# A change to a kernel

A Trainium2 kernel in raw Bass. Each change is traced through the code before it is run; then its result is given, and at the end why.

## The inputs

From the reference program:

~~~python
kernel_name = 'mk_xattn_seq_d4_seqx_r4_80d237'
~~~

The reference program's inputs, by name, type and shape:

~~~text
x: float32 [4, 512, 512]
ctx_2048: float32 [4, 512, 512]
mask_Bx1xSxS2_ff0: float32 [4, 1, 512, 512]
mask_1x1xSxS2_fc1: float32 [1, 1, 512, 512]
mask_Bx1xSxS2_ff1: float32 [4, 1, 512, 512]
L0_xattn_Wq: float32 [512, 512]
L0_xattn_bq: float32 [512]
L0_xattn_Wk: float32 [512, 128]
L0_xattn_bk: float32 [128]
L0_xattn_Wv: float32 [512, 128]
L0_xattn_bv: float32 [128]
L0_xattn_Wo: float32 [512, 512]
L0_xattn_bo: float32 [512]
L0_xattn_gamma: float32 [512]
L0_xattn_beta: float32 [512]
L1_xattn_ln1_s: float32 [512]
L1_xattn_ln1_b: float32 [512]
L1_xattn_w_qkv: float32 [512, 1536]
L1_xattn_b_qkv: float32 [1536]
L1_xattn_w_ao: float32 [512, 512]
L1_xattn_b_ao: float32 [512]
L1_xattn_ln2_s: float32 [512]
L1_xattn_ln2_b: float32 [512]
L1_xattn_w_q: float32 [512, 512]
L1_xattn_b_q: float32 [512]
L1_xattn_w_kv: float32 [512, 1024]
L1_xattn_b_kv: float32 [1024]
L1_xattn_w_co: float32 [512, 512]
L1_xattn_b_co: float32 [512]
L1_xattn_ln3_s: float32 [512]
L1_xattn_ln3_b: float32 [512]
L1_xattn_w1: float32 [512, 2048]
L1_xattn_b1: float32 [2048]
L1_xattn_w2: float32 [2048, 512]
L1_xattn_b2: float32 [512]
L2_xattn_ln1_w: float32 [512]
L2_xattn_ln1_b: float32 [512]
L2_xattn_ln2_w: float32 [512]
L2_xattn_ln2_b: float32 [512]
L2_xattn_maa_x: float32 [512]
L2_xattn_maa_w1: float32 [512, 160]
L2_xattn_maa_w2: float32 [5, 32, 512]
L2_xattn_maa_stack: float32 [1, 5, 512]
L2_xattn_time_decay: float32 [512]
L2_xattn_td_w1: float32 [512, 64]
L2_xattn_td_w2: float32 [64, 512]
L2_xattn_u: float32 [32, 16, 1]
L2_xattn_Wr: float32 [512, 512]
L2_xattn_Wk: float32 [512, 512]
L2_xattn_Wv: float32 [512, 512]
L2_xattn_Wg: float32 [512, 512]
L2_xattn_Wo: float32 [512, 512]
L2_xattn_gn_w: float32 [512]
L2_xattn_gn_b: float32 [512]
L2_xattn_ffn_maa_k: float32 [512]
L2_xattn_ffn_maa_r: float32 [512]
L2_xattn_Wfk: float32 [512, 512]
L2_xattn_Wfr: float32 [512, 512]
L2_xattn_Wfv: float32 [512, 512]
L3_xattn_ln1_w: float32 [512]
L3_xattn_ln1_b: float32 [512]
L3_xattn_ln2_w: float32 [512]
L3_xattn_ln2_b: float32 [512]
L3_xattn_maa_x: float32 [512]
L3_xattn_maa_w1: float32 [512, 160]
L3_xattn_maa_w2: float32 [5, 32, 512]
L3_xattn_maa_stack: float32 [5, 512]
L3_xattn_time_decay: float32 [512]
L3_xattn_decay_w1: float32 [512, 64]
L3_xattn_decay_w2: float32 [64, 512]
L3_xattn_faaaa: float32 [32, 16]
L3_xattn_Wr: float32 [512, 512]
L3_xattn_Wk: float32 [512, 512]
L3_xattn_Wv: float32 [512, 512]
L3_xattn_Wg: float32 [512, 512]
L3_xattn_Wo: float32 [512, 512]
L3_xattn_gn_w: float32 [512]
L3_xattn_gn_b: float32 [512]
L3_xattn_ffn_maa_k: float32 [512]
L3_xattn_ffn_maa_r: float32 [512]
L3_xattn_ffn_Wk: float32 [512, 512]
L3_xattn_ffn_Wr: float32 [512, 512]
L3_xattn_ffn_Wv: float32 [512, 512]
~~~

## The kernel

This version passes the check below. Parts that the changes do not touch are left out, as marked.

~~~python
from contextlib import ExitStack
import concourse.bass as bass
from concourse import mybir
F32 = mybir.dt.float32
F32R = mybir.dt.float32r
ALU = mybir.AluOpType
ACT = mybir.ActivationFunctionType
AX = mybir.AxisListType
P = 128
B, L, H = 4, 512, 512
C = H // P
FFN = 4
WSLOTS = 3
RING = 3
RING0 = 4
OBANK = 7
LAG = 2
PSLOTS = LAG + 1
VECTORS = ['bq0', 'bk0', 'ln1_s', 'ln1_b', 'bq1', 'bk1', 'ln2_s', 'ln2_b', 'bq2', 'bk2', 'ln3_s', 'ln3_b',
           'b1_0', 'b1_1', 'b1_2', 'b1_3']
RWKV_VECTORS = ['ln1_w', 'ln1_b', 'ln2_w', 'ln2_b', 'maa_x', 'maa_k', 'maa_w', 'maa_v', 'maa_r', 'maa_g',
                'decay', 'u', 'gn_w', 'gn_b', 'ffn_k', 'ffn_r']
for _layer in (2, 3):
    VECTORS += [f'{n}_{_layer}' for n in RWKV_VECTORS]
COL = {n: C * k for k, n in enumerate(VECTORS)}
ROWS = {0: ['bv', 'bo', 'gamma', 'beta'], 1: ['bv', 'b_ao', 'bv2', 'b_co', 'b2']}
NROWS = 4
BLOCKS = ['kv0', 'q0', 'o0', 'q1', 'k1', 'v1', 'o1', 'k2', 'v2', 'q2', 'o2',
          'up_0', 'up_1', 'down_0', 'up_2', 'down_1', 'up_3', 'down_2', 'down_3']
for _layer in (2, 3):
    BLOCKS += [f'{n}_{_layer}' for n in ('small', 'k', 'r', 'v', 'g', 'o', 'fk', 'fr', 'fv')]
SMALL_MAA, SMALL_TD1, SMALL_TD2 = 0, C * 160, C * 224
HEADS = 8
HS = 16
BLOCK = 8
NB = L // BLOCK
class Signal:
    def __init__(self, sem, known):
        self.sem, self.count, self.known, self.marks = sem, 0, known, {}
    def reach(self, *label):
        self.count += 1
        assert label not in self.marks, label
        self.marks[label] = self.count
        return self.sem, 1
    def when(self, *label):
        return self.sem, (self.known[label] if self.known is not None else 1)
class Ring:
    def __init__(self, known):
        self.labels, self.known = [], known
    def take(self, *label):
        self.labels.append(label)
        n = len(self.labels) - 1
        return RING0 + n % RING, self.labels[n - RING] if n >= RING else None
    def bank(self, *label):
        return RING0 + (self.known[label] if self.known is not None else 0) % RING
SIGNALS = ['tile_ready', 'scores_ready', 'context_ready', 'mlp_ready', 'fresh_ready',
           'act_emptied', 'dve_emptied', 'exp_done', 'act_done', 'scores_taken', 'dve_done', 'inverse_done',
           'pool_done', 'normalised']
LOADS = ['x_in', 'xT_in', 'ctx_in', 'rows_in', 'mask0_in', 'mask1_in', 'mask2_in', 's0_in', 'mixers_in', 'stack0', 'stack1', 'x_stored']
def build(nc, a, known, samples=B):
    base = -(-nc.sbuf_base // 32) * 32
    top = nc.sbuf_usable_end
    def place(name, shape, offset, dt=F32):
        n = 1
        for s in shape[1:]:
            n *= s
        assert base + offset + 4 * n <= top, (name, offset + 4 * n)
        return nc.alloc_sbuf_tensor_at(name, shape, dt, offset=base + offset), offset + -(-4 * n // 32) * 32
    at = 0
    x, at = place('x', [P, C, H], at)
    ctxT, at = place('ctxT', [P, C, L], at)
    wring, at = place('wring', [P, WSLOTS, C * H], at)
    maskA, at = place('maskA', [P, C, L], at)
    maskB, at = place('maskB', [P, C, L], at)
    neg, at = place('neg', [P, C, L], at)
    khi0, _ = place('khi0', [P, L], at - 4 * C * L, F32R)
    klo0, _ = place('klo0', [P, L], at - 4 * (C - 1) * L, F32R)
    cols, at = place('cols', [P, C * len(VECTORS)], at)
    scaled, at = place('scaled', [P, 3 * C], at)
    ident, at = place('ident', [P, P], at)
    head_sum, at = place('head_sum', [P, P], at)
    centre, at = place('centre', [P, P], at)
    masks, at = place('masks', [P, 16], at)
    stats, at = place('stats', [P, C, 6], at)
    moments, at = place('moments', [P, C, 2], at)
    rstd, at = place('rstd', [P, C], at)
    varep, at = place('varep', [P, C], at)
    minus_half, at = place('minus_half', [P, 32], at)
    top_common = at
    rows, at = place('rows', [P, NROWS, H], at)
    srcT, at = place('srcT', [P, C, L], at)
    v1, at = place('v1', [P, C, H], at)
    v0, _ = place('v0', [P, C, 8, 32], at - 8192)
    oT, at = place('oT', [P, C, L], at)
    probs, at = place('probs', [P, PSLOTS, C, L], at)
    xn, _ = place('xn', [P, C, H], at - 4 * PSLOTS * C * L)
    pT, at = place('pT', [P, 4, C, L], at)
    hidden, _ = place('hidden', [P, C, L], at - 4 * (4 + PSLOTS - 1) * C * L)
    hidden_hi, _ = place('hidden_hi', [P, 2, C, L], at - 4 * 4 * C * L, F32R)
    hidden_lo, _ = place('hidden_lo', [P, 2, C, L], at - 4 * 2 * C * L, F32R)
    mlp_w, _ = place('mlp_w', [P, 2, 2, C * H], at, F32R)
    qstack, at = place('qstack', [96, 2, 4, L], at, F32R)
    kstack, at = place('kstack', [96, 2, 4, L], at, F32R)
    split, at = place('split', [P, 2, L], at)
    hi, at = place('hi', [P, 4, L], at, F32R)
    lo, at = place('lo', [P, 4, L], at, F32R)
    row_max, at = place('row_max', [P, PSLOTS, C], at)
    row_sum, at = place('row_sum', [P, PSLOTS, C], at)
    row_inv, at = place('row_inv', [P, PSLOTS, C], at)
    at = top_common
    xa, at = place('xa', [P, C, L + 1], at)
    sx, at = place('sx', [P, C, L], at)
    mix, at = place('mix', [P, 4, C, L], at)
    xn2, _ = place('xn2', [P, C, H], at - 16 * C * L)
    low_z = at
    ffn_w, at = place('ffn_w', [P, 2, 2, C * H], at, F32R)
    low_act = at
    act_hi, at = place('act_hi', [P, 3, C, L], at, F32R)
    act_lo, _ = place('act_lo', [P, 4, C, L], low_z - 16 * C * L, F32R)
    zstack, over = place('zstack', [96, 5, L], low_z, F32R)
    tdh, over = place('tdh', [64, L], over)
    decay, over = place('decay', [P, C, L], low_z + 8 * C * H)
    kT, over = place('kT', [P, 2, L], over)
    rT, over = place('rT', [P, 2, L], over)
    assert over <= low_act
    z, over = place('z', [32, 2, L], low_act)
    pairs, over = place('pairs', [P, NB, 2, HS], low_act)
    other, over = place('other', [P, 4, 256], over)
    fresh, over = place('fresh', [P, NB, HS], over)
    assert over <= low_act + 8 * C * L
    mixers3, _ = place('mixers3', [96, 5 * H], at)
    w2, at = place('w2', [P, C, L // 2], at)
    w4, at = place('w4', [P, C, L // 4], at)
    w8, at = place('w8', [P, C, L // 8], at)
    vT, at = place('vT', [P, 2, L], at)
    mix_w3, over = place('mix_w3', [96, 5 * H], at, F32R)
    v_blocks, at = place('v_blocks', [P, C, 4, 2, 4, HS], at)
    k_tok, at = place('k_tok', [P, C, P], at)
    assert over <= at
    hvar, at = place('hvar', [P, C, HEADS], at)
    hroot, at = place('hroot', [P, C, HEADS], at)
    hinv, at = place('hinv', [P, C, HEADS], at)
    rk1, at = place('rk1', [P, L // 2], at)
    s0, at = place('s0', [P, C, HS], at)
    s0c, at = place('s0c', [P, C, HS], at)
    smean, at = place('smean', [P, C], at)
    mixers2, _ = place('mixers2', [96, 5 * H], low_z - 12 * C * L)
    mix_w2, over = place('mix_w2', [96, 5 * H], at, F32R)
    yT, at = place('yT', [P, L], at)
    sqT, at = place('sqT', [P, L], at)
    rstd_j, at = place('rstd_j', [P, C, HEADS, HS], at)
    gT, at = place('gT', [P, C, L], at)
# ... lines 153 to 158 left out
    yn, _ = place('yn', [P, C, L], top_common)
# ... lines 160 to 163 left out
    recT, _ = place('recT', [P, C, L], low_z - 16 * C * L)
    with ExitStack() as stack:
        ps = stack.enter_context(nc.psum_tensor('ps', [P, 8, 512], F32))
# ... lines 167 to 169 left out
        by_parity = [{n: stack.enter_context(nc.semaphore(f'{n}_{p}')) for n in SIGNALS + LOADS if n not in KEPT} for p in range(2)]
# ... lines 171 to 176 left out
        act_done, dve_done, pool_done = S['act_done'], S['dve_done'], S['pool_done']
        def col(name, c):
            return cols[:, COL[name] + c:COL[name] + c + 1]
        with nc.Block() as block:
            @block.sync
            def _(sp):
                sp.dma_start(cols[:, :], a['cols']).then_inc(setup_in, 16)
                sp.dma_start(ident[:, :], a['ident']).then_inc(setup_in, 16)
# ... lines 185 to 188 left out
        with nc.Block() as block:
            @block.gpsimd
            def _(pool):
# ... lines 192 to 196 left out
            def _(dve):
# ... lines 198 to 233 left out
        for l in (2, 3):
            SPLIT |= {f'{n}_{l}': (ffn_w, k) for k, n in enumerate(('o', 'fk', 'fr', 'fv'))}
# ... lines 236 to 246 left out
        def act_w(act, name, *first):
            buf, k = SPLIT[name]
            w_wait(act, name)
            if k >= 2:
                order = MLP_ORDER if buf is mlp_w else [f'{n}_{name[-1]}' for n in ('o', 'fk', 'fr', 'fv')]
# ... lines 252 to 266 left out
        def three(w, src):
            return ((w[0], src[0]), (w[1], src[0]), (w[0], src[1]))
        def to_T3(pe, tile, name, src, oc, fin, ready=None):
            for fc in range(C):
                if ready is not None:
                    ready(fc)
                for k, (w, x_) in enumerate(three(w_parts(name), src)):
                    m = nc.tensor.matmul(tile, w[:, fc * H + oc * P:fc * H + (oc + 1) * P], x_[:, fc, :],
                                         start=(fc == 0 and k == 0), stop=(fc == C - 1 and k == 2))
            m.then_inc(*fin)
        def to_N3(pe, tile, name, src, tc, fin=None, ready=None, begins=True, ends=True):
            for fc in range(C):
                if ready is not None:
                    ready(fc)
                for k, (w, x_) in enumerate(three(w_parts(name), src)):
                    m = nc.tensor.matmul(tile, x_[:, fc, tc * P:(tc + 1) * P], w[:, fc * H:(fc + 1) * H],
                                         start=(begins and fc == 0 and k == 0), stop=(ends and fc == C - 1 and k == 2))
            if fin is not None:
                m.then_inc(*fin)
            return m
        def to_T(pe, tile, w, src, oc, base_=0, fin=None, fcs=range(C), ready=None):
            for fc in fcs:
                if ready is not None:
                    ready(fc)
                m = nc.tensor.matmul(tile, w[:, base_ + fc * H + oc * P:base_ + fc * H + (oc + 1) * P],
                                     src[:, fc, :], start=(fc == 0), stop=(fc == C - 1))
            if C - 1 in fcs:
                m.then_inc(*fin)
        def to_N(pe, tile, w, src, tc, n=H, base_=0, fin=None, ready=None):
            for fc in range(C):
                if ready is not None:
                    ready(fc)
                m = nc.tensor.matmul(tile[:, 0:n], src[:, fc, tc * P:(tc + 1) * P],
                                     w[:, fc * H + base_:fc * H + base_ + n], start=(fc == 0), stop=(fc == C - 1))
            m.then_inc(*fin)
        def dve_stats(dve, tag, tc):
            nc.vector.bn_stats(stats[:, tc, :], x[:, tc, :]).then_inc(*dve_done.reach('stats', tag, tc))
            dve.wait_ge(*dve_done.when('stats', tag, tc))
            nc.vector.bn_aggr(moments[:, tc, :], stats[:, tc, :]).then_inc(*dve_done.reach('moments', tag, tc))
        def dve_normalise(dve, tag, tc, out):
            dve.wait_ge(*pool_done.when('rstd', tag, tc))
            nc.vector.tensor_scalar(out[:, tc, :], x[:, tc, :], moments[:, tc, 0:1], rstd[:, tc:tc + 1],
                                    ALU.subtract, ALU.mult).then_inc(*dve_done.reach('xn', tag, tc))
        def dve_norm(dve, tag, out, before, after=None):
            for tc in range(C + 1):
                if tc < C:
                    before(tc)
                    dve_stats(dve, tag, tc)
                if tc > 0:
                    dve_normalise(dve, tag, tc - 1, out)
                    if after is not None:
                        after(tc - 1)
        def pool_norm(pool, tag, eps, tiles=range(C)):
            for tc in tiles:
                pool.wait_ge(*dve_done.when('moments', tag, tc))
                nc.gpsimd.tensor_scalar(varep[:, tc:tc + 1], moments[:, tc, 1:2], 1.0, eps, ALU.mult, ALU.add)\
                    .then_inc(*pool_done.reach('varep', tag, tc))
# ... lines 324 to 340 stand in the diff
            for c in chunks:
                act.wait_ge(*tile_ready.when('lnT', tag, c))
                nc.scalar.activation(out[:, c, shift:shift + L], ps[:, ring.bank('lnT', tag, c), :], ACT.Identity,
                                     bias=col(bcol, c), scale=col(wcol, c)).then_inc(*act_emptied.reach('lnT', tag, c))
                if parts:
                    act.wait_ge(*act_emptied.when('lnT', tag, c))
                    nc.scalar.activation(hi[:, c, :], out[:, c, :], ACT.Copy).then_inc(*act_done.reach('srcT_hi', c))
        class Attention:
            def __init__(self, tag, hd, groups, vcols, vblk, voff, qblk, kblk, koff, src, oblk, bq, bk, scale, mask, rowbv, rowbo):
                self.tag, self.hd, self.groups, self.vcols = tag, hd, groups, vcols
                self.vblk, self.voff, self.qblk, self.kblk, self.koff = vblk, voff, qblk, kblk, koff
                self.src, self.oblk, self.bq, self.bk, self.scale, self.mask = src, oblk, bq, bk, scale, mask
                self.kt = 3 * hd
                self.rowbv, self.rowbo = rowbv, rowbo
                self.shared = groups == 8
                self.heads = 4 * groups
                self.owner = 'adad' if self.shared else 'aaaa'
            def qi(self, g):
                return g if self.shared else g % 2
            def ki(self, g):
                return 2 + g % 2
            def parts(self, kind, g):
                if kind == 'k' and self.shared:
                    return khi0[:, :], klo0[:, :]
                idx = self.qi(g) if kind == 'q' else self.ki(g)
                return hi[:, idx, :], lo[:, idx, :]
        cross_src = ctxT
        A0 = Attention(0, 16, 8, 128, 'kv0', 128, 'q0', 'kv0', 0, cross_src, 'o0', 0, 'bk0', 0.25, maskA, 0, 1)
        A1 = Attention(1, 32, 4, 512, 'v1', 0, 'q1', 'k1', 0, srcT, 'o1', 1, 'bk1', 32.0 ** -0.5, maskB, 0, 1)
        A2 = Attention(2, 32, 4, 512, 'v2', 0, 'q2', 'k2', 0, cross_src, 'o2', 2, 'bk2', 32.0 ** -0.5, maskA, 2, 3)
        def pe_q(pe, A, g, fcs=range(C), tile=None, ready=None):
            tile = take(pe, 'q', A.tag, g) if tile is None else tile
            to_T(pe, tile, weights(A.qblk), srcT, g, fcs=fcs, ready=ready, fin=tile_ready.reach('q', A.tag, g) if C - 1 in fcs else None)
            return tile
        def pe_k(pe, A, g, fcs=range(C), tile=None, ready=None):
            label = ('k', A.tag) if A.shared else ('k', A.tag, g)
            tile = take(pe, *label) if tile is None else tile
            to_T(pe, tile, weights(A.kblk), A.src, 0 if A.shared else g, base_=A.koff, fcs=fcs, ready=ready,
                 fin=tile_ready.reach(*label) if C - 1 in fcs else None)
            return tile
        def pe_values(pe, A, tiles=range(C)):
            w_wait(pe, A.vblk)
            for tc in tiles:
                to_N(pe, take(pe, 'v', A.tag, tc), weights(A.vblk), A.src, tc, n=A.vcols, base_=A.voff,
                     fin=tile_ready.reach('v', A.tag, tc))
        def pe_queries(pe, A, chunks=None):
            w_wait(pe, A.qblk)
            if A.tag == 0:
                pe.wait_ge(sems['xT_in'], 16)
            for g in (range(4 if A.shared else 2) if chunks is None else chunks):
                pe_q(pe, A, g, ready=(lambda fc: pe.wait_ge(*act_emptied.when('lnT', f'ln{A.tag}', fc))) if A.tag > 0 and g == 0 else None)
        def pe_attention(pe, A):
            t = A.tag
            if t == 0:
                w_wait(pe, A.kblk)
                pe.wait_ge(sems['ctx_in'], 16)
                pe_k(pe, A, 0)
                pe_queries(pe, A, (0,))
                pe_values(pe, A)
                pe_queries(pe, A, (1, 2, 3))
            if t == 1:
                pe_queries(pe, A, (0,))
                w_wait(pe, A.kblk)
                pe_k(pe, A, 0)
                pe_queries(pe, A, (1,))
                pe_k(pe, A, 1)
                pe_values(pe, A)
            if t == 2:
                pe_queries(pe, A)
                pe_values(pe, A, (2, 3))
            part = None
            for n in range(A.heads + LAG + 1):
                g, i = divmod(n, 4)
                m = n - LAG
# ... lines 415 to 420 stand in the diff
                    pair = (2 * half, 2 * half + 1)
                    if n < A.heads and not (A.shared and half == 1):
                        for qc in (range(C) if A.shared else pair):
                            if n >= 1:
                                if A.shared:
                                    pe.wait_ge(*S['scores_taken'].when(t, n - 1, qc))
                                else:
                                    pe.wait_ge(*dve_done.when('sm', t, n - 1, qc))
                            nc.tensor.matmul(ps[:, qc, :], qstack[0:A.kt, g % 2, i, qc * P:(qc + 1) * P],
                                             kstack[0:A.kt, g % 2, 0 if A.shared else i, :], start=True, stop=True)\
                                .then_inc(*S['scores_ready'].reach(t, n, qc))
                    for kc in pair:
                        if m >= 0 and mi == 0 and vg >= 0:
                            if kc == 0:
                                if first and vg > 0:
                                    pe.wait_ge(*act_done.when('context', t, (vg // 2 if A.shared else vg) - 1))
                                if vg == 0:
                                    for tc in range(C):
                                        pe.wait_ge(*dve_emptied.when('v', t, tc))
                            for h in range(4):
                                evac_wait(pe, ('pT', t, 4 * vg + h, kc))
                            for h in range(4):
                                lhs = v0[:, kc, vg, :] if A.shared else v1[:, kc, (4 * vg + h) * 32:(4 * vg + h + 1) * 32]
                                ins = nc.tensor.matmul(ps[32 * h:32 * h + 32, OBANK, :], lhs, pT[:, h, kc, :],
                                                       start=(kc == 0 and first), stop=(kc == C - 1 and final))
                            ins.then_inc(*S['context_ready'].reach(t, vg, kc))
                    if 0 <= m < A.heads:
                        for kc in pair:
                            tile = take(pe, 'pT', t, m, kc)
                            for qc in range(C):
                                if kc == 0:
                                    pe.wait_ge(*S['normalised'].when(t, m, qc))
                                ins = nc.tensor.transpose(tile[:, qc * P:(qc + 1) * P],
                                                          probs[:, m % PSLOTS, qc, kc * P:(kc + 1) * P], ident[:, :])
                            ins.then_inc(*tile_ready.reach('pT', t, m, kc))
                    if not A.shared and g + 2 < A.groups and i < 2:
                        part = (pe_q, pe_k)[i](pe, A, g + 2, fcs=(2 * half, 2 * half + 1), tile=None if half == 0 else part)
            w_wait(pe, A.oblk)
            for tc in range(C):
                to_N(pe, take(pe, 'out', t, tc), weights(A.oblk), oT, tc, fin=tile_ready.reach('out', t, tc),
                     ready=(lambda fc: pe.wait_ge(*act_done.when('context', t, fc))) if tc == 0 else None)
        stack_counts = {}
        def stack_total(A, g):
            return stack_counts[(A.tag, g)]
        totals = [0, 0]
        for A in (A0, A1, A2):
            for g in range(A.groups):
                totals[g % 2] += 16 * (15 if A.shared else 24)
                stack_counts[(A.tag, g)] = totals[g % 2]
        def sp_stack(sp, A, g, kinds='qk'):
            t, s = A.tag, sems[f'stack{g % 2}']
            def copy(out, in_):
                return sp.dma_start(out.bitcast(F32), in_.bitcast(F32))
            if g >= 2:
                sp.wait_ge(*S['scores_ready'].when(t, 4 * (g - 2) + 3, C - 1))
            elif t > 0:
                sp.wait_ge(*S['scores_ready'].when(t - 1, (31 if t == 1 else 15), C - 1))
# ... lines 478 to 517 left out
        def act_attention(act, A):
# ... lines 519 to 541 left out
            for n in range(A.heads + LAG + 1):
                g, i = divmod(n, 4)
                m = n - LAG
                if m >= 5 and (m - 1) % 4 == 0 and (not A.shared or (m // 4) % 2 == 0):
# ... lines 546 to 548 left out
                    nc.scalar.activation(oT[:, c, :], ps[:, OBANK, :], ACT.Copy).then_inc(*act_done.reach('context', t, c))
                for step in (('x0', 'e0', 'x1', 'e2', 'x2', 'x3') if A.shared else ('e0', 'e1', 'x0', 'x1', 'e2', 'e3', 'x2', 'x3', 's')):
# ... lines 551 to 558 left out
            nc.scalar.activation(oT[:, c, :], ps[:, OBANK, :], ACT.Copy).then_inc(*act_done.reach('context', t, c))
# ... lines 560 to 654 left out
                g, i = divmod(n - 1, 4)
                if not A.shared and g + 2 < A.groups:
                    if i == 1:
                        pool_split(pool, A, 'q', g + 2)
                    if i == 2:
                        pool_split(pool, A, 'k', g + 2)
                for qc in range(C):
                    pool.wait_ge(*S['inverse_done'].when(t, n - 1, qc // 2))
                    p = probs[:, (n - 1) % PSLOTS, qc, :]
                    nc.gpsimd.tensor_scalar(p, p, row_inv[:, (n - 1) % PSLOTS, qc:qc + 1], 1.0, ALU.mult, ALU.mult)\
                        .then_inc(*S['normalised'].reach(t, n - 1, qc))
        def pool_neg(pool, A):
            pool.wait_ge(sems[f'mask{A.tag}_in'], 16)
            if A.tag == 2:
                pool.wait_ge(*dve_done.when('sm', 1, 15, C - 1))
            ins = None
            for qc in range(C):
                ins = nc.gpsimd.tensor_scalar(neg[:, qc, :], A.mask[:, qc, :], -1.0, 10000.0, ALU.add, ALU.mult)
            ins.then_inc(*pool_done.reach('neg', A.tag))
        MIX_ROW = {'k': 0, 'w': 1, 'v': 2, 'r': 3, 'g': 4}
        MIX_AT = {'w': 3, 'k': 0, 'v': 1, 'r': 2, 'g': 3}
        HI_AT = {'xk2': 0, 'xr2': 1, 'gated': 2, 'kk': 2}
        def mix_wait(eng, l, name, c):
            eng.wait_ge(*(dve_done if c == C - 1 and name != 'g' else pool_done).when('mix', l, name, c))
        def pe_rwkv(pe, l):
            pe_norm_turn(pe, f'a{l}', xn2)
            w_wait(pe, f'small_{l}')
            small = weights(f'small_{l}')
            FIRST = {'k': 3, 'r': OBANK, 'v': 2}
            def mixer(part, fc):
                n0, rows_ = ((0, 128), (128, 32))[part]
                pe.wait_ge(*dve_done.when('xin', l, fc))
                m = nc.tensor.matmul(ps[0:rows_, part, :], small[:, SMALL_MAA + fc * 160 + n0:SMALL_MAA + fc * 160 + n0 + rows_],
                                     mix[:, 1, fc, :], start=(fc == 0), stop=(fc == C - 1))
                if fc == C - 1:
                    m.then_inc(*tile_ready.reach('z', l, part))
            def decay_in(fc, mixed):
                src = mix[:, MIX_AT['w'], fc, :] if mixed else xa[:, fc, 1:L + 1]
                if mixed:
                    pe.wait_ge(*dve_emptied.when('mix', l, 'w', fc))
                m = nc.tensor.matmul(ps[0:64, 2, :], small[:, SMALL_TD1 + fc * 64:SMALL_TD1 + (fc + 1) * 64], src,
                                     start=(fc == 0 and not mixed), stop=(fc == C - 1 and mixed))
                if fc == C - 1 and mixed:
                    m.then_inc(*tile_ready.reach('td', l))
            def mixing(name, c):
                f = MIX_ROW[name]
                if c == 0:
                    pe.wait_ge(*dve_done.when('z_lo', l, name))
                    pe.wait_ge(*(act_emptied.when('z', l, int(f == 4)) if name in 'vg' else act_done.when('z_hi2', l, name)))
                tile = take(pe, 'mix', l, name, c)
                nc.tensor.matmul(tile, MIX_W[l][0:96, f * H + c * P:f * H + (c + 1) * P], zstack[0:96, f, :],
                                 start=True, stop=True).then_inc(*tile_ready.reach('mix', l, name, c))
            def project(hg, name, fcs=range(C)):
                if hg == 0 and 0 in fcs:
                    w_wait(pe, f'{name}_{l}')
                tile = take(pe, f'{name}p', l, hg) if hg > 0 else ps[:, FIRST[name], :]
                to_T(pe, tile, weights(f'{name}_{l}'), mix[:, MIX_AT[name]], hg, fcs=fcs,
# ... lines 712 to 717 stand in the diff
            pe.wait_ge(*(pool_done if l == 2 else dve_done).when('mix_w', l))
            for c in range(3):
                mixing('w', c)
            decay_in(2, False)
            mixing('w', 3)
            decay_in(3, False)
            for c in range(C):
                mixing('k', c)
                decay_in(c, True)
            for c in range(C):
                mixing('r', c)
                mixer(1, c)
            for c in range(C):
                mixing('v', c)
                project(0, 'k', (c,))
            pe.wait_ge(*act_emptied.when('td', l))
            for c in range(C):
                nc.tensor.matmul(take(pe, 'decay', l, c), small[0:64, SMALL_TD2 + c * P:SMALL_TD2 + (c + 1) * P], tdh[:, :],
                                 start=True, stop=True).then_inc(*tile_ready.reach('decay', l, c))
            for c in range(C):
                mixing('g', c)
                project(0, 'r', (c,))
            project(0, 'v')
            y_bank = ps[:, OBANK, :]
            def gate(c):
                if c == 0:
                    w_wait(pe, f'g_{l}')
                to_T(pe, take(pe, 'gp', l, c), weights(f'g_{l}'), mix[:, MIX_AT['g']], c, fin=tile_ready.reach('gp', l, c),
                     ready=(lambda fc: mix_wait(pe, l, 'g', fc)) if c == 0 else None)
            def values_to_tokens(hg):
                pe.wait_ge(*act_emptied.when('vp', l, hg))
                tile = take(pe, 'vt', l, hg)
                for tc in range(C):
                    m = nc.tensor.matmul(tile[:, tc * P:(tc + 1) * P], vT[:, hg % 2, tc * P:(tc + 1) * P], centre[:, :],
                                         start=True, stop=True)
                m.then_inc(*tile_ready.reach('vt', l, hg))
            def pair_sums(hg, level):
                if level == 0 and hg > 0:
                    pe.wait_ge(*dve_done.when('y_tok', l, hg - 1, 3))
                pe.wait_ge(*dve_done.when('rk', l, hg, level))
                bank, src = ((0, rk0[:, :]), (1, rk1[:, :]), (2, rk2[:, :, :, :]))[level]
                nc.tensor.matmul(ps[:, bank, 0:256 if level == 1 else 512], head_sum[:, :], src, start=True, stop=True)\
                    .then_inc(*tile_ready.reach('sums', l, hg, level))
            def pair_sums4(hg):
                pe.wait_ge(*dve_done.when('rk', l, hg, 4))
                for part in range(2):
                    nc.tensor.matmul(take(pe, 'sums4', l, hg, part), head_sum[:, :], rk4[:, 2 * part:2 * part + 2, :, :],
                                     start=True, stop=True).then_inc(*tile_ready.reach('sums4', l, hg, part))
            def bonus_low(hg):
                if hg > 0:
                    pe.wait_ge(*act_done.when('yT', l, hg - 1))
                pe.wait_ge(*dve_emptied.when('sums', l, hg, 2))
                nc.tensor.matmul(y_bank, centre[:, :], rk0[:, :], start=True, stop=False, skip_group_check=True)
                nc.tensor.matmul(y_bank.rearrange('p (b two) -> p b two', two=2)[:, :, 1], centre[:, :], rk1[:, :],
                                 start=False, stop=False, skip_group_check=True)
                by4 = y_bank.rearrange('p (b two t) -> p b two t', two=2, t=2)
                for s in range(2):
                    m = nc.tensor.matmul(by4[:, :, 1, :], centre[:, :], rk2[:, s, :, :], start=False, stop=False,
# ... lines 776 to 785 left out
            def keys_to_tokens(hg):
                pe.wait_ge(*dve_done.when('k8', l, hg))
                tile = take(pe, 'kt', l, hg)
                for tc in range(C):
                    m = nc.tensor.transpose(tile[:, tc * P:(tc + 1) * P], kT[:, hg % 2, tc * P:(tc + 1) * P], ident[:, :])
# ... lines 791 to 821 left out
            def tokens_to_y(hg):
                pe.wait_ge(*dve_done.when('y_tok', l, hg, 3))
                for tc in range(C):
                    for p in range(4):
                        m = nc.tensor.matmul(y_bank[32 * p:32 * p + 32, tc * P:(tc + 1) * P], y_tok[:, p, tc, :], ident[:, :],
# ... lines 827 to 830 left out
                tile = take(pe, 'var', l, hg)
                for tc in range(C):
                    m = nc.tensor.matmul(tile[:, tc * HEADS:(tc + 1) * HEADS], sqT[:, tc * P:(tc + 1) * P],
                                         masks[:, 4:4 + HEADS], start=True, stop=True)
                m.then_inc(*tile_ready.reach('var', l, hg))
            def roots_to_features(hg):
                pe.wait_ge(*(dve_done if hg == C - 1 else pool_done).when('rstd_j', l, hg))
                tile = take(pe, 'rs', l, hg)
                for tc in range(C):
                    m = nc.tensor.transpose(tile[:, tc * P:(tc + 1) * P],
                                            rstd_j[:, tc, :, :].rearrange('p h j -> p (h j)'), ident[:, :])
                m.then_inc(*tile_ready.reach('rs', l, hg))
            def wo(fc, tiles=range(C)):
                if fc == 0 and 0 in tiles:
                    parts_wait(pe, f'o_{l}')
                    pe.wait_ge(*dve_done.when('y_tok', l, C - 1, 3))
                pe.wait_ge(*dve_done.when('gated_lo', l, fc))
                for tc in tiles:
                    for k, (w, x_) in enumerate(three(w_parts(f'o_{l}'), (act_hi[:, 2], act_lo[:, 2]))):
                        m = nc.tensor.matmul(ps[:, tc, :], x_[:, fc, tc * P:(tc + 1) * P], w[:, fc * H:(fc + 1) * H],
                                             start=(fc == 0 and k == 0), stop=(fc == C - 1 and k == 2), skip_group_check=True)
                    if fc == C - 1:
                        m.then_inc(*tile_ready.reach('wo', l, tc))
            def middle(hg, n):
                if hg + 1 < C:
                    project(hg + 1, 'krv'[n])
                else:
                    gate(n)
            for hg in range(C):
                values_to_tokens(hg)
                pair_sums(hg, 0)
                pair_sums(hg, 1)
                middle(hg, 0)
                pair_sums(hg, 2)
                keys_to_tokens(hg)
                if hg > 0:
                    variance(hg - 1)
                fresh_state(hg)
                pair_sums4(hg)
                bonus_low(hg)
                middle(hg, 1)
                if hg == C - 1:
                    gate(C - 1)
                if hg > 0:
                    roots_to_features(hg - 1)
                bonus_high(hg)
                from_state(hg)
                middle(hg, 2)
                if hg < C - 1:
                    tokens_to_y(hg)
            wo(0, (0, 1))
            tokens_to_y(C - 1)
            wo(0, (2, 3))
            variance(C - 1)
            wo(1)
            roots_to_features(C - 1)
            wo(2)
# ... lines 888 to 893 stand in the diff
                    for k, (w, x_) in enumerate(three(w_parts(f'fk_{l}'), (act_hi[:, 0], act_lo[:, 1]))):
                        m = nc.tensor.matmul(ps[:, c, :], w[:, fc * H + c * P:fc * H + (c + 1) * P], x_[:, fc, :],
                                             start=(fc == 0 and k == 0), stop=(fc == C - 1 and k == 2), skip_group_check=True)
                    if fc == C - 1:
                        m.then_inc(*tile_ready.reach('fk', l, c))
            parts_wait(pe, f'fr_{l}')
            for tc in range(C):
                to_N3(pe, ps[:, RING0 + tc, :], f'fr_{l}', (act_hi[:, 1], act_lo[:, 2]), tc, tile_ready.reach('fr', l, tc),
                      ready=(lambda fc: pe.wait_ge(*dve_done.when('xr2_lo', l, fc))) if tc == 0 else None)
            parts_wait(pe, f'fv_{l}')
            for tc in range(C):
# ... lines 905 to 910 stand in the diff
                    dve.wait_ge(*act_emptied.when('lnT', tag, c))
                    if c % 2 and tag[0] == 'a':
                        dve.wait_ge(*pool_done.when('sx', tag, c))
                        return
                    if c == 0:
                        dve.wait_ge(*pool_done.when('prev', tag))
                    nc.vector.tensor_tensor(sx[:, c, :], xa[:, c, 0:L], xa[:, c, 1:L + 1], ALU.subtract)\
                        .then_inc(*dve_done.reach('sx', tag, c))
                for k, (at_, name, out_label) in enumerate(mixes):
                    for c in range(C + 1):
                        if c < C:
                            if k == 0:
                                shift(c)
                                if c % 2 == 0 or tag[0] == 'f':
                                    dve.wait_ge(*dve_done.when('sx', tag, c))
                            nc.vector.scalar_tensor_tensor(mix[:, at_, c, :], sx[:, c, :], col(f'{name}_{l}', c),
                                                           xa[:, c, 1:L + 1], ALU.mult, ALU.add)\
                                .then_inc(*dve_done.reach(out_label, l, c))
                        if c > 0 and then is not None:
                            then(out_label, c - 1, at_)
            shift_mix(f'a{l}', ((1, 'maa_x', 'xin'),))
            if l == 2:
                dve.wait_ge(sems['s0_in'], 16)
                nc.vector.tensor_reduce(smean[:, :], s0[:, :, :], AX.X, ALU.add).then_inc(*dve_done.reach('s0_sum'))
                dve.wait_ge(*dve_done.when('s0_sum'))
                nc.vector.tensor_scalar(smean[:, :], smean[:, :], 1.0 / HS, None, ALU.mult).then_inc(*dve_done.reach('s0_mean'))
                dve.wait_ge(*dve_done.when('s0_mean'))
                nc.vector.tensor_tensor(s0c[:, :, :], s0[:, :, :], smean[:, :].unsqueeze(2).to_broadcast([P, C, HS]),
                                        ALU.subtract).then_inc(*dve_done.reach('s0c'))
            def mixed(name, chunks=range(C)):
                for c in chunks:
                    dve.wait_ge(*tile_ready.when('mix', l, name, c))
                    if name == 'v':
                        dve.wait_ge(*tile_ready.when('z', l, 1))
                    if name == 'g':
                        dve.wait_ge(*tile_ready.when('td', l))
                    nc.vector.scalar_tensor_tensor(mix[:, MIX_AT[name], c, :], ps[:, ring.bank('mix', l, name, c), :],
                                                   col(f'maa_{name}_{l}', c), sx[:, c, :], ALU.add, ALU.mult)\
                        .then_inc(*dve_emptied.reach('mix', l, name, c))
                    if c == C - 1 and name not in 'gw':
                        dve.wait_ge(*dve_emptied.when('mix', l, name, c))
                        m = mix[:, MIX_AT[name], c, :]
                        nc.vector.tensor_tensor(m, m, xa[:, c, 1:L + 1], ALU.add).then_inc(*dve_done.reach('mix', l, name, c))
            def z_low(name):
                dve.wait_ge(*act_done.when('z_hi', l, name))
                nc.vector.tensor_tensor(zstack[32:64, MIX_ROW[name], :], z[:, 'wkrvg'.index(name) % 2, :],
                                        zstack[0:32, MIX_ROW[name], :].bitcast(F32), ALU.subtract)\
                    .then_inc(*dve_done.reach('z_lo', l, name))
            z_low('w')
            z_low('k')
            mixed('w')
            z_low('r')
            mixed('k')
            z_low('v')
            mixed('r')
            mixed('v')
            z_low('g')
            def tokens(ap, t):
# ... lines 969 to 1147 left out
        def act_rwkv(act, l):
# ... lines 1149 to 1160 left out
            FIRST = {'k': 3, 'r': OBANK, 'v': 2}
# ... lines 1162 to 1204 left out
            def y_out(hg):
# ... lines 1206 to 1208 left out
                nc.scalar.activation(sqT[:, :], ps[:, OBANK, :], ACT.Square).then_inc(*act_done.reach('sqT', l, hg))
                nc.scalar.activation(yT[:, :], ps[:, OBANK, :], ACT.Copy).then_inc(*act_done.reach('yT', l, hg))
# ... lines 1211 to 1270 left out
            for tc in range(C):
                act.wait_ge(*tile_ready.when('fr', l, tc))
                nc.scalar.activation(gT[:, tc, :], ps[:, RING0 + tc, :], ACT.Sigmoid)\
# ... lines 1274 to 1338 left out
        with nc.Block() as block:
            @block.sync
            def _(sp):
# ... lines 1342 to 1344 left out
        for b in range(samples):
# ... lines 1346 to 1351 left out
            with nc.Block() as block:
                @block.tensor
                def _(pe):
                    pe_attention(pe, A0)
                    pe_norm_turn(pe, 'ln1', xn)
# ... lines 1357 to 1361 left out
                    pe_norm_turn(pe, 'ln2', xn)
                    pe_attention(pe, A2)
                    pe_norm_turn(pe, 'ln3', xn)
# ... lines 1365 to 1386 left out
                def _(act):
                    act_attention(act, A0)
                    act_norm(act, 'ln1', srcT, 'ln1_s', 'ln1_b')
# ... lines 1390 to 1394 left out
                    act_norm(act, 'ln2', srcT, 'ln2_s', 'ln2_b')
                    act_attention(act, A2)
                    act_w(act, 'up_0', S['scores_ready'].when(2, 15, C - 1))
                    act_norm(act, 'ln3', srcT, 'ln3_s', 'ln3_b', parts=True)
# ... lines 1399 to 1420 left out
                def _(dve):
                    dve_attention(dve, A0)
                    def affine(tc):
                        dve.wait_ge(*dve_done.when('xn', 'ln0', tc))
                        nc.vector.tensor_tensor(xn[:, tc, :], xn[:, tc, :], rows[:, 2, :], ALU.mult)\
                            .then_inc(*dve_done.reach('gamma', tc))
                    dve_norm(dve, 'ln0', xn, lambda tc: residual(dve, 0, tc), affine)
                    dve_norm(dve, 'ln1', xn, lambda tc: dve.wait_ge(*pool_done.when('x0', tc)))
                    dve_attention(dve, A1)
                    dve_norm(dve, 'ln2', xn, lambda tc: residual(dve, 1, tc))
                    dve_values(dve, A2, range(C))
                    dve_attention(dve, A2)
                    dve_norm(dve, 'ln3', xn, lambda tc: residual(dve, 2, tc))
# ... lines 1434 to 1453 left out
                def _(pool):
# ... lines 1455 to 1462 left out
                    pool_norm(pool, 'ln0', 1e-6, (0, 1))
                    for tc in range(C):
                        pool.wait_ge(*dve_done.when('gamma', tc))
                        nc.gpsimd.tensor_tensor(x[:, tc, :], xn[:, tc, :], rows[:, 3, :], ALU.add)\
                            .then_inc(*pool_done.reach('x0', tc))
                        if tc + 2 < C:
                            pool_norm(pool, 'ln0', 1e-6, (tc + 2,))
                    pool_norm(pool, 'ln1', 1e-5)
                    pool_neg(pool, A1)
                    pool.wait_ge(sems['rows_in'], 32)
                    pool_bias(pool, 1, A1.rowbo, lambda e, tc: e.wait_ge(*dve_done.when('xn', 'ln1', tc)))
                    pool_attention(pool, A1)
                    pool_norm(pool, 'ln2', 1e-5)
# ... lines 1476 to 1478 left out
                    pool_bias(pool, 2, A2.rowbo, lambda e, tc: e.wait_ge(*dve_done.when('xn', 'ln2', tc)))
                    pool_attention(pool, A2)
                    pool_w(pool, 'up_0')
                    pool_norm(pool, 'ln3', 1e-5)
                    pool.wait_ge(sems['rows_in'], 48)
                    pool_w(pool, 'up_1')
                    pool_bias(pool, 'mlp', 0, lambda e, tc: e.wait_ge(*dve_done.when('xn', 'ln3', tc)))
# ... lines 1486 to 1495 left out
                def _(sp):
# ... lines 1497 to 1506 left out
                    sp.wait_ge(*pool_done.when('x0', C - 1))
# ... lines 1508 to 1527 left out
                    sp.wait_ge(*tile_ready.when('lnT', 'ln3', C - 1))
# ... lines 1529 to 1546 left out
        with nc.Block() as block:
            @block.sync
            def _(sp):
# ... lines 1550 to 1560 left out
def _arrays(v):
# ... lines 1562 to 1587 left out
    for l in (2, 3):
# ... lines 1589 to 1596 left out
        for n, w in (('k', g('Wk')), ('r', g('Wr')), ('v', g('Wv')), ('g', g('Wg')), ('o', g('Wo')),
                     ('fk', wf['k']), ('fr', wf['r']), ('fv', wf['v'])):
            blk[f'{n}_{l}'] = _block(w.T)
        ms = g('maa_stack').reshape(5, H)
        vec |= {f'{n}_{l}': g(n) for n in ('ln1_w', 'ln1_b', 'ln2_w', 'ln2_b', 'maa_x', 'gn_w', 'gn_b')}
        vec |= {f'maa_{n}_{l}': ms[i] for i, n in enumerate('kwvrg')}
# ... lines 1603 to 1608 left out
    d['ident'] = np.eye(P, dtype=np.float32)
# ... lines 1610 to 1620 left out
def kernel(**inputs):
# ... lines 1622 to 1626 left out
    for _ in range(2):
# ... lines 1628 to 1633 left out
~~~

## The check

Each version is built for the chip and then run in the instruction-level simulator with its race detector on. The run must end, and the outputs must be finite and agree with the reference within bounds. A version can fail by a data race, a semaphore race, a deadlock, NaN or inf, wrong values, a read of memory that it has not written, or a refusal by the build. The simulator fills memory that was never written with NaN and refuses most reads of bytes that still belong to an earlier tile.

## Change 1, to the kernel above

~~~diff
--- before.py
+++ after.py
@@ -324,17 +324,35 @@
                 pool.wait_ge(*pool_done.when('varep', tag, tc))
                 nc.gpsimd.tensor_tensor(rstd[:, tc:tc + 1], varep[:, tc:tc + 1], minus_half[:, 0:1], ALU.pow)\
                     .then_inc(*pool_done.reach('rstd', tag, tc))
+        def fill(pe, tile, n, at_=0):
+            for _ in range(n):
+                nc.tensor.matmul(tile[:, at_ * P:(at_ + 1) * P], ident[:, :], ident[:, :], start=True, stop=True)
         def pe_turn(pe, tag, src, what, wait, matrix=None):
             for c in range(C):
                 tile = take(pe, what, tag, c)
                 for t in range(C):
-                    wait(pe, c, t)
+                    wait(pe, c, t, tile)
                     m = nc.tensor.transpose(tile[:, t * P:(t + 1) * P], src[:, t, c * P:(c + 1) * P],
                                             (ident if matrix is None else matrix)[:, :])
                 m.then_inc(*tile_ready.reach(what, tag, c))
+        FILL = {'ln1': (2, 2, 3, 4), 'ln2': (0, 0, 0, 0), 'ln3': (0, 0, 7, 3)}
+        for l in (2, 3):
+            FILL |= {f'a{l}': (0, 0, 7, 3), f'f{l}': (6, 6, 6, 3)}
         def pe_norm_turn(pe, tag, src):
-            def wait(pe, c, t):
+            def wait(pe, c, t, tile):
                 if c == 0:
+                    if (tag, t) == ('ln1', 0):
+                        fill(pe, tile, 3)
+                        pe.wait_ge(*dve_done.when('moments', 'ln0', 3))
+                        fill(pe, tile, 5)
+                        pe.wait_ge(*pool_done.when('rstd', 'ln0', 3))
+                        fill(pe, tile, 4)
+                        pe.wait_ge(*pool_done.when('x0', 2))
+                        fill(pe, tile, 5)
+                        pe.wait_ge(*dve_done.when('moments', tag, 0))
+                        fill(pe, tile, 5)
+                        pe.wait_ge(*pool_done.when('rstd', tag, 0))
+                    fill(pe, tile, FILL[tag][t], t)
                     pe.wait_ge(*dve_done.when('xn', tag, t))
             pe_turn(pe, tag, src, 'lnT', wait)
         def act_norm(act, tag, out, wcol, bcol, shift=0, parts=False, chunks=range(C)):
@@ -415,6 +433,10 @@
                 mg, mi = divmod(m, 4)
                 vg = mg - 1
                 first, final = (vg % 2 == 0, vg % 2 == 1) if A.shared else (True, True)
+                if t == 0 and n in (1, 2):
+                    fill(pe, ps[:, OBANK, :], 6 - 2 * n)
+                if t == 2 and n == 0:
+                    fill(pe, ps[:, OBANK, :], 5)
                 if n < A.heads and i == 0:
                     pe.wait_ge(sems[f'stack{g % 2}'], stack_total(A, g))
                 for half in range(2):
@@ -712,6 +734,7 @@
                      fin=tile_ready.reach(f'{name}p', l, hg) if C - 1 in fcs else None,
                      ready=(lambda fc: mix_wait(pe, l, name, fc)) if hg == 0 else None)
             for fc in range(C):
+                fill(pe, ps[:, 1, :], (3, 2, 3, 0)[fc])
                 mixer(0, fc)
             decay_in(0, False)
             decay_in(1, False)
@@ -888,6 +911,7 @@
             wo(3)
             pe_norm_turn(pe, f'f{l}', xn2)
             parts_wait(pe, f'fk_{l}')
+            fill(pe, ps[:, 0, :], 7)
             for fc in range(C):
                 pe.wait_ge(*dve_done.when('xk2_lo', l, fc))
                 for c in range(C):
@@ -905,6 +929,8 @@
                 to_N3(pe, ps[:, tc, :], f'fv_{l}', (act_hi[:, 2], act_lo[:, 3]), tc, tile_ready.reach('fv', l, tc),
                       ready=(lambda fc: pe.wait_ge(*dve_done.when('kk_lo', l, fc))) if tc == 0 else None)
             pe.wait_ge(*act_emptied.when('fr', l, C - 1))
+            if l == 3:
+                fill(pe, ps[:, RING0, :], 5)
         def dve_rwkv(dve, l):
             def shift_mix(tag, mixes, then=None):
                 def shift(c):
~~~

### Trace

1. The hunks, in order.
- `fill(pe, tile, n, at_)` is new: n matmuls of `ident` by `ident` into 128 columns of a PSUM tile, with no semaphore.
- `pe_turn` calls `wait(pe, c, t, tile)`. `FILL` is a new dict. `pe_norm_turn` fills the ring tile (banks 4 to 6) before each `xn` wait, and for `ln1`, t=0 adds five waits on `dve_done` and `pool_done`.
- `pe_attention` fills bank 7 (`OBANK`) for t=0 at n=1,2 and for t=2 at n=0.
- `pe_rwkv` fills bank 1 before `mixer(0, fc)`, with 3, 2, 3, 0 matmuls.
- Bank 0 gets 7 fills before `fk`.
- For l=3, bank 4 gets 5 fills at the end.

2. Is `fill` legal? Its operands are `ident[:, :]`, an fp32 [128,128] tensor in SBUF, and its output is `tile[:, at_*P:(at_+1)*P]`, 128 fp32 columns. With at_ up to 3 that ends at column 512, exactly one 2 KiB bank. The stationary and the moving operand are the same tensor, both only read. The Trainium skill's PSUM page allows TensorE an fp32 write of at most 512 columns into one bank, and this is within it.

3. Is `ident` loaded before its first read, now at n=1 of A0? `sp.dma_start(ident[:, :], ...)` sits in a setup `nc.Block()` ahead of the sample blocks. The wait on `setup_in` lies in lines left out. In the printed lines A0's `pe_k`, `pe_queries` and `pe_values` wait for weights, ctx and xT, none for ident, and the older transposes wait only on `normalised`. The load therefore has to be closed by the setup block, as it must be for `cols` and `centre`. No printed line leaves it open.

4. Names. `FILL` starts with `ln1`, `ln2`, `ln3`, and the loop adds `a2`, `f2`, `a3`, `f3`. The calls of `pe_norm_turn` use `ln1`, `ln2`, `ln3`, `a{l}` and `f{l}`, so every key exists. `pe_turn` has one printed caller, whose `wait` takes four arguments. A caller in lines left out cannot be judged.

5. The five waits for `ln1`. The labels exist: `dve_stats` reaches ('moments','ln0',3); `pool_norm(pool, 'ln0', 1e-6, (tc + 2,))` at tc=1 reaches ('rstd','ln0',3); the x0 loop reaches ('x0',2); `ln1` moments and rstd 0 come from the usual calls. Can they deadlock? By hand on the pool: rstd ln0 0 and 1, x0 0, rstd 2, x0 1, rstd 3, x0 2, x0 3, then rstd ln1 0. On DVE: stats 0, stats 1, xn 0, gamma 0, stats 2, xn 1, gamma 1, stats 3, xn 2 and so on.
DVE's xn 2 needs rstd 2, which needs x0 0, which needs gamma 0, already issued. Pool's rstd 3 needs moments 3, issued before xn 2. DVE moments ln1 0 comes after DVE's ln0 steps and itself waits on the pool only for x0 0. None of these needs a PE step after the `out` matmuls, which PE has already issued. All five also precede ('xn','ln1',0), which PE awaited before. The chain has no cycle, and the waits use the same monotone counters.

6. The fill now writes the ring tile before the `xn` wait. Did safety of that tile rest on `xn`? `tile = take(pe, what, tag, c)` runs first, and `Ring.take` returns the label three takes back for its evacuation wait. For `ln1`, c=0 the four takes before it are ('out',0,0..3), so the awaited occupant is ('out',0,1), the same bank. `take`'s body is left out, but other producers, such as `pe_values`, write straight after `take` with no further guard.

7. Uses that bypass the ring need their own look. `fr` writes `ps[:, RING0 + tc, :]`, banks 4 to 7, read by ACT's Sigmoid. The next lnT take (`a3`) comes after `pe.wait_ge(*act_emptied.when('fr', l, C - 1))`. ACT evacuates in FIFO order, so all four reads are finished there.
For `a2` after the MLP, `FILL` is (0,0,7,3): PE has already waited for xn 1 before the first fill, and DVE issued residuals 0, 1 and 2 before that. For `f`, fills start at t=0, but `wo` occupies banks 0 to 3, outside the ring. These cases hold.

8. Does a start=True fill at columns t·128 spoil transposes already in the tile? The skill says `first_mm` clears bits over the bank, not data. Regions 0 to t−1 keep their data and receive no further accumulation, and the transpose then overwrites region t. The filler at t=0 of `ln1` is overwritten the same way. Finite values stay right.

9. Bank 7 in A0. The fills are 4 at n=1 and 2 at n=2. The first real write needs vg ≥ 0 and mi=0, so m=4, n=6, with start=True at kc=0 on each quadrant. The last earlier reader is `fr` tile 3 of the previous sample, awaited at the end of `pe_rwkv`. For A2, n=0: the last reader is ACT's context copy of A1, and PE waits for `act_done.when('context', t, fc)`, fc 0 to 3, in A1's `out`. A2's first context matmul also starts at n=6, so ACT cannot be reading the bank at the fill.

10. Bank 1 before `mixer`. `mixer(0, ·)` accumulates in bank 0, and `mixer(1, ·)` begins later in bank 1 with start at fc=0. Interleaved fills do not touch bank 0's bits, because the zero region is one bank. Earlier readers: for l=3 the `fv` residual of tile 1. Its result is in `x`, which the norm reads, and PE has waited on all four `xn` of `a3`. For l=2 the MLP's residual, if it used bank 1, precedes xn `a2` the same way.

11. Bank 0 before `fk`: the preceding `pe_norm_turn(f{l})` waits on all four `xn`, each after the read of its `wo` tile. The first `fk` matmul has start=True at fc=0, k=0. Bank 4 at the end: written after the `fr` wait, while the `fv` readers use banks 0 to 3. The next user is a PE write in the next sample, in queue order.

12. Weighing it: the fills' results are all overwritten by start=True writes or never read. The riskiest access is the fill of the lnT tile ahead of `xn`, closed by `take(pe, what, tag, c)` and by the `fr` wait for direct users of banks 4 to 7. Left-out lines (the body of `take`, possible other `pe_turn` callers) keep a small doubt. The forecast is a pass.

Verdict before the run: it passes the check (chance of passing: 89 in 100).

### Result

The version passed the check. It also gave the right result on a Trainium2 chip.

## Why change 1 passed

A near version read memory that it had not written, or went out of bounds:

~~~text
RuntimeError: Attempt to read data for sbuf tensor steady_59 (id: 16) accessed memory that's potentially conflicting with
  - ident_60 (line 68, 
~~~

From that version to this one:

~~~diff
--- before.py
+++ after.py
@@ -78,5 +78,4 @@
     cols, at = place('cols', [P, C * len(VECTORS)], at)
     scaled, at = place('scaled', [P, 3 * C], at)
-    steady, _ = place('steady', [P, 2 * P], at)
     ident, at = place('ident', [P, P], at)
     head_sum, at = place('head_sum', [P, P], at)
@@ -326,7 +325,7 @@
                 nc.gpsimd.tensor_tensor(rstd[:, tc:tc + 1], varep[:, tc:tc + 1], minus_half[:, 0:1], ALU.pow)\
                     .then_inc(*pool_done.reach('rstd', tag, tc))
-        def fill(pe, tile, n):
+        def fill(pe, tile, n, at_=0):
             for _ in range(n):
-                nc.tensor.matmul(tile[:, 0:2 * P], ident[:, :], steady[:, :], start=True, stop=True)
+                nc.tensor.matmul(tile[:, at_ * P:(at_ + 1) * P], ident[:, :], ident[:, :], start=True, stop=True)
         def pe_turn(pe, tag, src, what, wait, matrix=None):
             for c in range(C):
@@ -354,5 +353,5 @@
                         fill(pe, tile, 5)
                         pe.wait_ge(*pool_done.when('rstd', tag, 0))
-                    fill(pe, tile, FILL[tag][t])
+                    fill(pe, tile, FILL[tag][t], t)
                     pe.wait_ge(*dve_done.when('xn', tag, t))
             pe_turn(pe, tag, src, 'lnT', wait)
~~~

The riskiest points are what `fill` reads and which columns it writes.

It reads `ident[:, :]` for both operands. `ident` is a separately placed tensor filled by `sp.dma_start(ident[:, :], a['ident'])`.

The near version streamed `steady[:, :]`. It was placed with `steady, _ = place('steady', [P, 2 * P], at)`, and discarding the new offset left `at` unchanged. `ident` therefore starts at the same byte: `steady` spans 1024 bytes per partition, `ident` the first 512 and `head_sum` the next 512. No printed line writes `steady` under its name. The message, as far as it is printed, names `steady_59` against `ident_60`. The deciding rule is the stated check: most reads of bytes that hold another tensor's data are refused, and this read by a matmul was. The message shows it; no skill page is needed.

The columns matter too. `fill(pe, tile, FILL[tag][t], t)` writes only block t, which the transpose then overwrites. The near version wrote `tile[:, 0:2 * P]`. With `FILL['ln1'][1]` equal to 2, that would overwrite the transpose already in columns 0 to 127 and likely give wrong values; not run, since the refused read stopped the run. The Trainium skill's PSUM page says `first_mm` clears bits, not data, so earlier blocks survive here.

The trace in hindsight. Steps 2, 3 and 8 decided it: `ident` is the operand for both sides, its load precedes the sample blocks, and each fill in `pe_norm_turn` keeps to the block its transpose overwrites. The recount agrees: bank 7 fills of 4 and 2, first context matmul at n=6, awaited occupant ('out', 0, 1), five waits with no cycle. 

Step 3 (the `setup_in` wait), step 6 (the body of `take`), and steps 7, 10 and 11 (the MLP and residual readers) rested partly on left-out lines; step 10's "if it used bank 1" was a guess. The simulator pass settles for its run that these reads were written and ordered. The separate chip run gave the right result.

To carry over. When dummy matmuls are added, check that their operand is a tensor written under that name, above all where it is an alias whose offset `place` discarded. Check also that each one writes only columns that hold no result still needed.
